# A change to a kernel

A Trainium2 kernel in Tile. Each change is traced through the code before it is run; then its result is given, and at the end why.

## The inputs

From the reference program:

~~~python
kernel_name = 'mk_adaln_d1_jaxref_r8_a389e4'
~~~

The reference program's inputs, by name, type and shape:

~~~text
L0_attn_x: float32 [16, 512, 128]
L0_attn_wq: float32 [128, 128]
L0_attn_bq: float32 [128]
L0_attn_wk: float32 [128, 128]
L0_attn_bk: float32 [128]
L0_attn_wv: float32 [128, 128]
L0_attn_bv: float32 [128]
L0_attn_wo: float32 [128, 128]
L0_attn_bo: float32 [128]
L0_ffn_gate_w: float32 [8, 128]
L0_ffn_w1: float32 [8, 128, 128]
L0_ffn_w2: float32 [8, 128, 128]
L0_ffn_w3: float32 [8, 128, 128]
L0_ffn_w1s: float32 [1, 128, 128]
L0_ffn_w2s: float32 [1, 128, 128]
L0_ffn_w3s: float32 [1, 128, 128]
L0_c: float32 [16, 128]
L0_wmod: float32 [128, 768]
~~~

## The kernel

This version passes the check below.

~~~python
import math
from contextlib import ExitStack
import numpy as np
import concourse.bass as bass
import concourse.tile as tile
from concourse import mybir
from concourse._compat import with_exitstack
F32 = mybir.dt.float32
BF16 = mybir.dt.bfloat16
I32 = mybir.dt.int32
AF = mybir.ActivationFunctionType
ALU = mybir.AluOpType
AX = mybir.AxisListType
PSUM = bass.MemoryType.PSUM
DRAM = bass.MemoryType.DRAM
P = 128
B, S, D = 16, 512, 128
H, DH, WINDOW = 16, 8, 32
E = 8
NT = S // P
QB = 64
NB = S // QB
QM = 32
KM = QM + 2 * WINDOW
U = 128
NU = S // U
G, J = 4, 4
SP = S + 2 * WINDOW
EPS = 1e-5
SCALE = DH ** -0.5
NEG = -1e30
GROUPS = (3, 3, 3, 3, 2)
SORTED = sum(GROUPS)
MAX_T = 4 * max(GROUPS)
QUAD = 4
def quads_of(nb):
    return -(-(2 * nb * NT + E - 1) // QUAD)
MAX_R = QUAD * quads_of(max(GROUPS))
@with_exitstack
def adaln_block(ctx: ExitStack, tc: tile.TileContext, x, wq, bq, wk, bk, wv, bv, wo, bo,
                gate_w, w1, w2, w3, w1s, w2s, w3s, c, wmod, k_wide, k_onehot, out):
    nc = tc.nc
    const = ctx.enter_context(tc.tile_pool(name="const", bufs=1))
    dram = ctx.enter_context(tc.tile_pool(name="dram", bufs=1, space=DRAM))
    x_p = ctx.enter_context(tc.tile_pool(name="x", bufs=6))
    wk_p = ctx.enter_context(tc.tile_pool(name="wk", bufs=3))
    def mm(o, lhsT, rhs, start=True, stop=True):
        nc.tensor.matmul(o, lhsT, rhs, start=start, stop=stop)
    small = const.tile([27, D], F32, name="small")
    nc.scalar.dma_start(out=small[0:16, :], in_=c)
    setup = ctx.enter_context(tc.tile_pool(name="setup", bufs=1))
    wmod_sb = wk_p.tile([P, QUAD, 3 * D], F32, tag="wg", name="wmod_sb", bufs=3).rearrange("p k c -> p (k c)")[:, 0 : 6 * D]
    nc.scalar.dma_start(out=wmod_sb, in_=wmod)
    n_first = 140
    wide_1 = const.tile([P, n_first], F32, name="wide_1")
    nc.sync.dma_start(out=wide_1, in_=k_wide[:, 0:n_first])
    ident = wide_1[:, 0:128]
    rank = wide_1[:, 128:136]
    head_of_row = wide_1[:, 136:140]
    xs = {}
    def load_x(b):
        if b < B:
            xs[b] = x_p.tile([P, NT, D], F32, tag="x", name=f"x{b}")
            nc.sync.dma_start(out=xs[b], in_=x[b].rearrange("(t p) d -> p t d", p=P))
    load_x(0)
    w_in_all = wk_p.tile([P, QUAD, D], F32, tag="xg", name="w_in", bufs=3)
    w_in = [w_in_all[:, n, :] for n in range(4)]
    nc.scalar.dma_start(out=w_in[0], in_=wq)
    nc.sync.dma_start(out=w_in[1], in_=wk)
    for n, v in enumerate((bq, bk)):
        nc.scalar.dma_start(out=small[24 + n : 25 + n, :], in_=v.unsqueeze(0))
    nc.sync.dma_start(out=small[16:24, :], in_=gate_w)
    nc.sync.dma_start(
        out=small[26:27, :].rearrange("o (n g c) -> o n g c", n=2, g=G),
        in_=bv.unsqueeze(0).rearrange("o (g n c) -> o n g c", n=2, g=G),
    )
    nc.sync.dma_start(out=w_in[2], in_=wv)
    packed = const.tile([P, k_onehot.shape[1]], BF16, name="packed")
    nc.sync.dma_start(out=packed, in_=k_onehot)
    ident_bf = packed[:, 0:128]
    query_of = packed[:, 128:256]
    band_m = packed[:, 256 : 256 + 3 * 4 * KM].rearrange("p (v i k) -> p v i k", v=3, i=4)
    n0 = 256 + 12 * KM
    band_w = packed[:, n0 : n0 + 2 * P].rearrange("p (h k) -> p h k", h=2)
    n0 += 2 * P
    add_w = packed[:, n0 : n0 + 3 * P].rearrange("p (v k) -> p v k", v=3)
    n0 += 3 * P
    pieces_0 = packed[:, n0 : n0 + 512]
    n0 += 512
    before = packed[:, n0 : n0 + P]
    n0 += P
    ones = packed[:, n0 : n0 + P]
    n0 += P
    onehot = packed[0 : 3 * E, n0 : n0 + E * P].rearrange("p (e k) -> p e k", e=E)
    load_x(1)
    wide_2 = const.tile([P, k_wide.shape[1] - n_first], F32, name="wide_2")
    nc.sync.dma_start(out=wide_2, in_=k_wide[:, n_first:])
    upto = wide_2[:, 0:64].rearrange("p (e k) -> p e k", e=E)
    count = wide_2[:, 64:192]
    full = wide_2[:, 192:208]
    load_x(2)
    nc.sync.dma_start(out=w_in[3], in_=wo)
    bo_rows = setup.tile([B, D], F32, name="bo_rows")
    nc.sync.dma_start(out=bo_rows, in_=bo.unsqueeze(0).to_broadcast([B, D]))
    ws_sb = const.tile([P, 3, D], F32, name="ws_sb")
    w1s_sb, w3s_sb, w2s_sb = (ws_sb[:, n, :] for n in range(3))
    experts = dram.tile([E, P, 3 * D], F32, name="experts")
    apart = const.tile([1, 1], F32, name="apart")
    zero = const.tile([P, D], F32, name="zero")
    neg_half = const.tile([P, NT], F32, name="neg_half")
    NPC = 5
    pieces_of = [const.tile([P, 4, G, 32], BF16, name=f"pieces{n}") for n in range(NPC)]
    NVO = 3
    v_own_of = [const.tile([P, 2, 4 * 8 * 32 + 16], F32, name=f"v_own{n}") for n in range(NVO)]
    smallT = const.tile([P, 27], F32, name="smallT")
    modT = const.tile([P, 6, B], F32, name="modT")
    wT = [const.tile([P, D], F32, name=f"wT{n}") for n in range(4)]
    wqT, wkT, wvT, woT = wT
    gate_wT = smallT[:, 16:24]
    bq_c, bk_c = (smallT[:, 24 + n : 25 + n] for n in range(2))
    mod_rows = dram.tile([B, 5, D], F32, name="mod_rows")
    def mod(m, b):
        return modT[:, m, b : b + 1]
    def rows_of(b, m0, m1, t):
        nc.sync.dma_start(
            out=t, in_=mod_rows[b : b + 1, m0:m1, :].rearrange("b m d -> b (m d)").to_broadcast([P, (m1 - m0) * D])
        )
    first_of = [sum(GROUPS[:g]) for g in range(len(GROUPS))] + list(range(SORTED, B))
    group_of = [g for g, nb in enumerate((*GROUPS, *[1] * (B - SORTED))) for _ in range(nb)]
    scores = [const.tile([P, nb * NT, E], F32, name=f"scores{g}") for g, nb in enumerate(GROUPS)]
    scores += [const.tile([P, NT, E], F32, name=f"scores_all{b}") for b in range(SORTED, B)]
    table = [dram.tile([MAX_R * P, D], F32, name=f"table{n}") for n in range(2)]
    result = [dram.tile([quads_of(nb) * QUAD * P, D], F32, name=f"result{g}") for g, nb in enumerate(GROUPS)]
    with ExitStack() as c1:
        act = c1.enter_context(tc.tile_pool(name="act", bufs=2))
        tiny = c1.enter_context(tc.tile_pool(name="tiny", bufs=4))
        ps_s = c1.enter_context(tc.tile_pool(name="ps_s", bufs=3, space=PSUM))
        ps_m = c1.enter_context(tc.tile_pool(name="ps_m", bufs=2, space=PSUM))
        def misc(name):
            return ps_m.tile([P, 512], F32, tag="m", name=name)
        def moments(b, name):
            stats = tiny.tile([P, NT, 6], F32, tag="stats", name=f"stats_{name}")
            mv = tiny.tile([P, NT, 2], F32, tag="mv", name=f"mv_{name}")
            for t in range(NT):
                nc.vector.bn_stats(stats[:, t, :], xs[b][:, t, :])
            for t in range(NT):
                nc.vector.bn_aggr(mv[:, t, :], stats[:, t, :])
            veps = tiny.tile([P, NT], F32, tag="veps", name=f"veps_{name}")
            rstd = tiny.tile([P, NT], F32, tag="rstd", name=f"rstd_{name}")
            shift = tiny.tile([P, NT], F32, tag="shift", name=f"shift_{name}")
            nc.gpsimd.tensor_scalar_add(veps, mv[:, :, 1], EPS)
            nc.gpsimd.tensor_tensor(rstd, veps, neg_half, ALU.pow)
            nc.gpsimd.tensor_scalar_mul(shift, mv[:, :, 0], -1.0)
            nc.gpsimd.tensor_tensor(shift, shift, rstd, ALU.mult)
            return rstd, shift
        def normalized(b, name, rstd, shift):
            xn = wk_p.tile([P, NT, D], F32, tag="xn", name=f"xn_{name}", bufs=1)
            for t in range(NT):
                nc.scalar.activation(
                    xn[:, t, :], xs[b][:, t, :], AF.Identity, bias=shift[:, t : t + 1], scale=rstd[:, t : t + 1]
                )
            return xn
        def transposed_to(ps, src):
            for t in range(NT):
                nc.tensor.transpose(ps[:, t * P : (t + 1) * P], src[:, t, :], ident)
        def padded(tag, b):
            t = act.tile([P, SP], F32, tag=tag, name=f"{tag}_{b}")
            nc.gpsimd.memset(t[:, 0:WINDOW], 0.0)
            nc.gpsimd.memset(t[:, SP - WINDOW : SP], 0.0)
            return t
        def turned_once(n, w):
            ps = misc(f"w_{n}")
            nc.tensor.transpose(ps[:, 0:D], w, ident)
            nc.vector.tensor_copy(wT[n], ps[:, 0:D])
        def modulated(m0, m1):
            ps = misc(f"mod_{m0}")
            for m in range(m0, m1):
                mm(ps[:, (m - m0) * B : (m - m0 + 1) * B], wmod_sb[:, m * D : (m + 1) * D], smallT[:, 0:B])
            nc.vector.tensor_copy(modT[:, m0:m1, :].rearrange("p m b -> p (m b)"), ps[:, 0 : (m1 - m0) * B])
        def before_first():
            half = setup.tile([B, D], F32, name="half")
            nc.scalar.activation(half, small[0:16, :], AF.Tanh, scale=0.5)
            turned_once(0, w_in[0])
            turned_once(1, w_in[1])
            nc.vector.scalar_tensor_tensor(half, half, 1.0, small[0:16, :], ALU.add, ALU.mult)
            nc.vector.tensor_scalar_mul(small[0:16, :], half, 0.5)
            ps = misc("small")
            nc.tensor.transpose(ps[:, 0:27], small, ident[0:27, 0:27])
            nc.vector.tensor_copy(smallT, ps[:, 0:27])
            modulated(0, 2)
            nc.vector.tensor_scalar_add(modT[:, 1, :], modT[:, 1, :], 1.0)
            turned_once(2, w_in[2])
        def zero_but_ones(t):
            nc.gpsimd.memset(t, 0.0)
            nc.gpsimd.memset(
                t[:, :, 0 : 4 * 8 * 32].rearrange("p s (m c) -> p s m c", c=32)[:, :, :, DH : DH + 1], 1.0
            )
        def operands():
            for t in v_own_of[:2]:
                zero_but_ones(t)
            for t in pieces_of[:2]:
                nc.gpsimd.tensor_copy(t.rearrange("p i g r -> p (i g r)"), pieces_0)
        def more_operands():
            for t in pieces_of[2:]:
                nc.gpsimd.tensor_copy(t.rearrange("p i g r -> p (i g r)"), pieces_0)
            zero_but_ones(v_own_of[2])
            nc.gpsimd.memset(zero, 0.0)
        def gate(t, shape, name):
            mag = setup.tile(shape, F32, name=f"mag_{name}")
            nc.vector.scalar_tensor_tensor(mag, t, -1.0, t, ALU.mult, ALU.max)
            nc.vector.tensor_scalar_max(mag, mag, 0.25)
            sign = setup.tile(shape, F32, name=f"sign_{name}")
            nc.vector.tensor_scalar(sign, t, 0.0, 2.0, ALU.is_ge, ALU.mult)
            nc.vector.scalar_tensor_tensor(t, sign, -1.0, mag, ALU.add, ALU.mult)
        def before_second():
            for n, w in enumerate((w1s, w3s, w2s)):
                nc.sync.dma_start(out=ws_sb[:, n, :], in_=w[0])
            ps = misc("rows")
            mm(ps[0:B, :], smallT[:, 0:B], wmod_sb[:, 2 * D : 6 * D])
            rows = wk_p.tile([P, QUAD, 3 * D], F32, tag="wg", name="setup_rows", bufs=3).rearrange("p k c -> p (k c)")[0:B, 0 : 5 * D]
            rows = rows.rearrange("b (m d) -> b m d", d=D)
            nc.vector.tensor_copy(rows[:, 0, :], ps[0:B, 0:D])
            nc.vector.tensor_copy(rows[:, 2:5, :].rearrange("p m d -> p (m d)"), ps[0:B, D : 4 * D])
            nc.vector.tensor_scalar_add(rows[:, 3, :], rows[:, 3, :], 1.0)
            for m in (0, 4):
                gate(rows[:, m, :], [B, D], f"rows{m}")
            yield
            wo_pairs = wk_p.tile([P, QUAD, D], F32, tag="xg", name="wo_pairs", bufs=3)[:, 0, :]
            nc.vector.tensor_copy(
                wo_pairs.rearrange("p (n g c) -> p n g c", n=2, g=G),
                w_in[3].rearrange("p (g n c) -> p n g c", n=2, g=G),
            )
            turned_once(3, wo_pairs)
            bv_c = setup.tile([P, B], F32, name="bv_c")
            nc.vector.tensor_copy(bv_c, smallT[:, 26:27].to_broadcast([P, B]))
            ps = misc("bo")
            mm(ps[0:B, 0:D], bv_c, wT[3])
            nc.vector.tensor_tensor(rows[:, 1, :], ps[0:B, 0:D], bo_rows, ALU.add)
            nc.vector.tensor_tensor(rows[:, 1, :], rows[:, 1, :], rows[:, 0, :], ALU.mult)
            nc.sync.dma_start(out=mod_rows[:, :, :], in_=rows)
            yield
            modulated(5, 6)
            gate(modT[:, 5, :], [P, B], "cols")
        def experts_and_zeros():
            for n, w in enumerate((w1, w3, w2)):
                nc.sync.dma_start(out=experts[:, :, n * D : (n + 1) * D], in_=w)
                yield
            for t in table:
                for n in range(0, MAX_R, 8):
                    nc.sync.dma_start(
                        out=t.rearrange("(r p) d -> p r d", p=P)[:, n : n + 8, :],
                        in_=zero.unsqueeze(1).to_broadcast([P, 8, D]),
                    )
                    yield
        class Batch:
            pass
        def project(b):
            m = made[b] = Batch()
            stat = moments(b, f"a{b}")
            yield
            xn = normalized(b, f"a{b}", *stat)
            yield
            m.hT = hT = padded("hT", b)
            ps = misc(f"xnT_{b}")
            transposed_to(ps, xn)
            nc.scalar.activation(hT[:, WINDOW : WINDOW + S], ps, AF.Identity, bias=mod(0, b), scale=mod(1, b))
            yield
            ps = misc(f"q_{b}")
            mm(ps, wqT, hT[:, WINDOW : WINDOW + S])
            qT = wk_p.tile([P, S], F32, tag="qT", name=f"qT_{b}", bufs=1)
            nc.scalar.activation(qT, ps, AF.Identity, bias=bq_c)
            m.q_own = act.tile([P, S // QM, J, QM], F32, tag="q_own", name=f"q_own_{b}")
            def separate(j):
                scaled = nc.vector.tensor_scalar_mul if b == 0 and j % 2 else nc.scalar.mul
                scaled(m.q_own[:, :, j, :], qT.rearrange("p (i q) -> p i q", q=QM), head_of_row[:, j : j + 1])
            yield
            separate(0)
            separate(1)
            yield
            ps = misc(f"k_{b}")
            mm(ps, wkT, hT[:, WINDOW : WINDOW + S])
            m.kT = kT = padded("kT", b)
            nc.scalar.activation(kT[:, WINDOW : WINDOW + S], ps, AF.Identity, bias=bk_c)
            separate(2)
            separate(3)
        def project_v(b):
            m = made[b]
            hT = m.hT
            m.v_own = []
            for half in range(2):
                ps = misc(f"v_{b}_{half}")
                for n in range(4):
                    i = half * 4 + n
                    mm(ps[:, n * D : (n + 1) * D], hT[:, i * QB : i * QB + P], wvT)
                t = v_own_of[(2 * b + half) % NVO]
                nc.scalar.copy(
                    t[:, :, 0 : 4 * 8 * 32].rearrange("p s (m c) -> p m s c", c=32)[:, :, :, 0:DH],
                    ps.rearrange("p (m s c) -> p m s c", s=2, c=DH),
                )
                m.v_own += [(t.rearrange("p s c -> p (s c)"), 8 * n) for n in range(4)]
                yield
        def edge(u):
            return 0 if u == 0 else 2 if u == NU - 1 else 1
        spare = []
        def score_banks(name):
            t = [ps_s.tile([P, 2, 512], F32, tag="s", name=f"{name}_{n}") for n in range(2)]
            return t, [t[g // 2][:, g % 2, :] for g in range(G)]
        def row_max(b, u, kT, q_own):
            neg = tiny.tile([P, 4, G], F32, tag="neg", name=f"neg_{b}_{u}")
            tiles, bank = score_banks(f"s_{b}_{u}")
            spare.append(tiles[1])
            for g in range(G):
                r = slice(32 * g, 32 * g + 32)
                mm(bank[g][:, 0 : 4 * KM], query_of[r], band_m[r, edge(u)].rearrange("p i k -> p (i k)"),
                   stop=False)
            for i in range(4):
                n = 4 * u + i
                for g in range(G):
                    r = slice(32 * g, 32 * g + 32)
                    mm(bank[g][:, i * KM : (i + 1) * KM], q_own[r, n].rearrange("p j q -> p (j q)"),
                       kT[r, n * QM : n * QM + KM], start=False, stop=i == 3)
            for n in range(2):
                nc.vector.tensor_reduce(
                    neg[:, :, 2 * n : 2 * n + 2].rearrange("p i g -> p g i"),
                    tiles[n][:, :, 0 : 4 * KM].rearrange("p g (i k) -> p g i k", i=4),
                    AX.X, ALU.max, negate=True,
                )
            pieces = pieces_of[(b * NU + u) % NPC]
            for n in range(3):
                nc.gpsimd.tensor_copy(pieces[:, :, :, n], neg)
                if n < 2:
                    nc.gpsimd.tensor_tensor(neg, neg, pieces[:, :, :, n], ALU.subtract)
            return pieces
        def shifts(b, u, pieces):
            ps = misc(f"neg_{b}_{u}")
            for i in range(4):
                mm(ps[:, i * P : (i + 1) * P], pieces[:, i].rearrange("p g r -> p (g r)"), ident_bf)
            sh = wk_p.tile([P, 512], BF16, tag="sh", name=f"sh_{b}_{u}")
            nc.scalar.copy(sh, ps)
            return sh
        def weights(b, u, kT, q_own, sh):
            tiles, bank = score_banks(f"t_{b}_{u}")
            rows = [slice(32 * g, 32 * g + 32) for g in range(G)]
            for h in range(2):
                for g in range(G):
                    mm(bank[g].rearrange("p (a h c) -> p a h c", a=2, h=2)[:, :, h, :],
                       band_w[rows[g], h, :], query_of[rows[g]].unsqueeze(1).to_broadcast([32, 2, P]),
                       start=h == 0, stop=False)
            for a in range(2):
                for g in range(G):
                    k0 = (2 * u + a) * QB
                    mm(bank[g][:, a * 256 : (a + 1) * 256], kT[rows[g], k0 : k0 + P],
                       q_own[rows[g], 4 * u + 2 * a : 4 * u + 2 * a + 2].rearrange("p h j q -> p (h j q)"),
                       start=False, stop=False)
            for g in range(G):
                mm(bank[g], add_w[rows[g], edge(u), :], sh[rows[g]], start=False)
            w = wk_p.tile([P, G, 512], F32, tag="w", name=f"w_{b}_{u}", bufs=2)
            def exp(n):
                nc.scalar.activation(w[:, 2 * n : 2 * n + 2, :], tiles[n], AF.Exp, scale=SCALE)
            exp(0)
            return w, lambda: exp(1)
        def average(b, u, w, v_own):
            t = spare.pop() if spare else ps_s.tile([P, 2, 512], F32, tag="s", name=f"o_{b}_{u}")
            spare.clear()
            w = w.rearrange("p g (a h j q) -> p g a h j q", a=2, h=2, j=J)
            for a in range(2):
                c = slice(4 * KM + a * QB, 4 * KM + (a + 1) * QB)
                v, m0 = v_own[2 * u + a]
                for s in range(2):
                    for n in range(2):
                        for g in range(G):
                            k0 = s * 4 * 8 * 32 + (m0 + 2 * g + n) * 32
                            mm(t[32 * g : 32 * g + 32, n, c], v[:, k0 : k0 + 32], w[:, g, a, :, 2 * n + s, :],
                               start=s == 0, stop=s == 1)
            raw = wk_p.tile([P, 2, U], F32, tag="raw", name=f"raw_{b}_{u}", bufs=2)
            nc.scalar.copy(raw, t[:, :, 4 * KM : 4 * KM + U])
            return raw
        def divide(b, u, raw, o):
            ps = misc(f"raw_{b}_{u}")
            for n in range(2):
                nc.tensor.transpose(ps[:, n * P : (n + 1) * P], raw[:, n, :], ident)
            both = ps[:, 0 : 2 * P].rearrange("p (k c) -> p k c", c=16)
            rec = tiny.tile([P, H], F32, tag="rec", name=f"rec_{b}_{u}", bufs=2)
            nc.vector.reciprocal(rec, both[:, :, DH])
            nc.vector.tensor_tensor(
                o[:, u, :].rearrange("p (k c) -> p k c", c=DH), both[:, :, 0:DH],
                rec.unsqueeze(2).to_broadcast([P, H, DH]), ALU.mult,
            )
        def load_rows(b):
            m = made[b]
            m.rows = wk_p.tile([P, 5, D], F32, tag="mb", name=f"mb_{b}", bufs=2)
            rows_of(b, 0, 5, m.rows.rearrange("p m d -> p (m d)"))
        def prepare(b):
            m = made[b]
            m.woT = wk_p.tile([P, D], F32, tag="wog", name=f"wog_{b}", bufs=2)
            nc.gpsimd.tensor_tensor(m.woT, woT, m.rows[:, 0, :], ALU.mult)
            nc.gpsimd.tensor_tensor(xs[b], xs[b], m.rows[:, 1, :].unsqueeze(1).to_broadcast([P, NT, D]), ALU.add)
        def finish(b):
            m = made[b]
            mb = m.rows[:, 2:5, :]
            ps = misc(f"oT_{b}")
            transposed_to(ps, m.o)
            oT = wk_p.tile([P, S], F32, tag="oT", name=f"oT_{b}", bufs=1)
            nc.scalar.copy(oT, ps)
            yield
            ps = misc(f"y_{b}")
            for t in range(NT):
                mm(ps[:, t * D : (t + 1) * D], oT[:, t * P : (t + 1) * P], m.woT)
            flat = xs[b].rearrange("p t d -> p (t d)")
            nc.vector.tensor_tensor(flat, ps, flat, ALU.add)
            stat = moments(b, f"f{b}")
            yield
            xn = normalized(b, f"f{b}", *stat)
            yield
            h2 = h2_of[b] = wk_p.tile([P, NT, D], F32, tag="h2", name=f"h2_{b}", bufs=4)
            for m, op in ((1, ALU.mult), (0, ALU.add)):
                nc.vector.tensor_tensor(h2, xn if m else h2, mb[:, m, :].unsqueeze(1).to_broadcast([P, NT, D]), op)
            yield
            ps = misc(f"h2T_{b}")
            transposed_to(ps, h2)
            h2T = h2T_of[b] = wk_p.tile([P, S], F32, tag="h2T", name=f"h2T_{b}", bufs=2)
            nc.scalar.copy(h2T, ps)
            yield
            ps = misc(f"lg_{b}")
            for t in range(NT):
                mm(ps[:, t * E : (t + 1) * E], h2T[:, t * P : (t + 1) * P], gate_wT)
            n = b - first_of[group_of[b]]
            nc.scalar.copy(
                scores[group_of[b]][:, n * NT : (n + 1) * NT, :].rearrange("p t e -> p (t e)"),
                ps[:, 0 : NT * E],
            )
            if b >= SORTED:
                routes[group_of[b]] = scores_of(b)
                return
            yield
            h = gated(f"sh_{b}", lambda o, w: mm(o, w, h2T), w1s_sb, w3s_sb)
            yield
            ps = misc(f"ys_{b}")
            for t in range(NT):
                mm(ps[:, t * D : (t + 1) * D], h[:, t * P : (t + 1) * P], w2s_sb)
            y = wk_p.tile([P, S], F32, tag="y", name=f"ysg_{b}", bufs=2)
            nc.vector.tensor_tensor(
                y.rearrange("p (t d) -> p t d", d=D), ps.rearrange("p (t d) -> p t d", d=D),
                mb[:, 2, :].unsqueeze(1).to_broadcast([P, NT, D]), ALU.mult,
            )
            nc.vector.tensor_tensor(flat, flat, y, ALU.add)
            nc.sync.dma_start(out=out[b].rearrange("(t p) d -> p t d", p=P), in_=xs[b])
            yield
        h2_of, h2T_of = {}, {}
        def gated(name, both, w_silu, w_mul):
            t = ps_s.tile([P, 2, 512], F32, tag="s", name=f"uv_{name}")
            both(t[:, 0, :], w_silu)
            both(t[:, 1, :], w_mul)
            a = wk_p.tile([P, 512], F32, tag="g", name=f"g_{name}", bufs=2)
            nc.scalar.activation(a, t[:, 0, :], AF.Tanh, scale=0.5)
            nc.vector.scalar_tensor_tensor(a, a, 1.0, t[:, 0, :], ALU.add, ALU.mult)
            h = wk_p.tile([P, 512], F32, tag="h", name=f"h_{name}", bufs=2)
            nc.vector.scalar_tensor_tensor(h, a, 0.5, t[:, 1, :], ALU.mult, ALU.mult)
            return h
        def choices(new, sc, n, top, one):
            def bc(t):
                return t.unsqueeze(2).to_broadcast([P, n, E])
            def best(p, k):
                m = top[:, k, :]
                nc.vector.tensor_reduce(m, p, AX.X, ALU.max)
                eq = new("r_eq", ["n", E])
                nc.vector.tensor_tensor(eq, p, bc(m), ALU.is_equal)
                nc.vector.tensor_tensor(eq, eq, rank.unsqueeze(1).to_broadcast([P, n, E]), ALU.mult)
                first = new("r_first", ["n"])
                nc.vector.tensor_reduce(first, eq, AX.X, ALU.max)
                one.append(new(f"r_one{k}", ["n", E]))
                nc.vector.tensor_tensor(one[k], eq, bc(first), ALU.is_equal)
            m = new("r_m", ["n"])
            nc.vector.tensor_reduce(m, sc, AX.X, ALU.max)
            nc.vector.tensor_tensor(sc, sc, bc(m), ALU.subtract)
            yield
            nc.scalar.activation(sc, sc, AF.Exp)
            yield
            tot = new("r_tot", ["n"])
            nc.vector.tensor_reduce(tot, sc, AX.X, ALU.add)
            nc.vector.reciprocal(tot, tot)
            nc.vector.tensor_tensor(sc, sc, bc(tot), ALU.mult)
            best(sc, 0)
            yield
            rest = new("r_rest", ["n", E])
            nc.vector.scalar_tensor_tensor(rest, one[0], -2.0, sc, ALU.mult, ALU.add)
            best(rest, 1)
        def maker(n, nr, g):
            def new(tag, shape, dtype=F32, bufs=1):
                most = math.prod({"n": MAX_T, "r": MAX_R}.get(k, k) for k in shape)
                shape = [{"n": n, "r": nr}.get(k, k) for k in shape]
                t = tiny.tile([P, most], dtype, tag=tag, name=f"{tag}_{g}", bufs=bufs)[:, 0 : math.prod(shape)]
                if len(shape) == 1:
                    return t
                names = "abc"[: len(shape)]
                return t.rearrange(
                    f"p ({' '.join(names)}) -> p {' '.join(names)}", **{x: k for x, k in zip(names[1:], shape[1:])}
                )
            return new
        scores_T = {}
        def scores_of(b):
            sc = scores[group_of[b]]
            new = maker(NT, 1, group_of[b])
            one = []
            yield from choices(new, sc, NT, new("r_top", [2, "n"], bufs=3), one)
            nc.vector.tensor_tensor(one[0], one[0], one[1], ALU.add)
            nc.vector.tensor_tensor(sc, sc, one[0], ALU.mult)
            p = tiny.tile([P, NT, 3, E], BF16, tag="r_pieces", name=f"r_pieces_{b}", bufs=2)
            for k in range(3):
                nc.vector.tensor_copy(p[:, :, k, :], sc)
                if k < 2:
                    nc.vector.tensor_tensor(sc, sc, p[:, :, k, :], ALU.subtract)
            yield
            ps = misc(f"scT_{b}")
            for t in range(NT):
                mm(ps[0 : 3 * E, t * P : (t + 1) * P], p[:, t].rearrange("p k e -> p (k e)"), ident_bf)
            sT = tiny.tile([3 * E, S], BF16, tag="scT", name=f"scT_{b}", bufs=2)
            nc.scalar.copy(sT, ps[0 : 3 * E, :])
            yield
            scores_T[b] = sT
        def route(g):
            nb, b0 = GROUPS[g], first_of[g]
            n, nr, n_e = nb * NT, quads_of(nb) * QUAD, 4 * nb
            sc = scores[g]
            new = maker(n, nr, g)
            r = sorts[g] = Batch()
            r.top = new("r_top", [2, "n"], bufs=3)
            one = []
            yield from choices(new, sc, n, r.top, one)
            mk = new("r_mk", ["n", E], BF16)
            nc.vector.tensor_tensor(mk, one[0], one[1], ALU.add)
            cnt = new("r_cnt", [E])
            nc.vector.tensor_reduce(cnt, mk.rearrange("p n e -> p e n"), AX.X, ALU.add)
            cnt_b = new("r_cntb", [E], BF16)
            nc.vector.tensor_copy(cnt_b, cnt)
            yield
            yield
            ps = misc(f"rk_{g}")
            mm(ps[:, 0 : n * E], before, mk.rearrange("p n e -> p (n e)"), stop=n == 1)
            for k in range(1, n):
                mm(ps[:, k * E : n * E], ones, mk[:, 0 : n - k].rearrange("p n e -> p (n e)"), start=False, stop=k == n - 1)
            mm(ps[:, 256 : 256 + E], ones, cnt_b)
            cmp_ = new("r_cmp", [E, 16])[:, :, 0:n_e]
            nc.vector.tensor_tensor(
                cmp_, ps[:, 256 : 256 + E].unsqueeze(2).to_broadcast([P, E, n_e]),
                full[:, 0:n_e].unsqueeze(1).to_broadcast([P, E, n_e]), ALU.is_gt,
            )
            tiles = new("r_tiles", [E])
            nc.vector.tensor_reduce(tiles, cmp_, AX.X, ALU.add)
            sq = new("r_sq", [E, E])
            nc.vector.tensor_tensor(sq, upto, tiles.unsqueeze(1).to_broadcast([P, E, E]), ALU.mult)
            ends = new("r_ends", [E])
            nc.vector.tensor_reduce(ends, sq, AX.X, ALU.add)
            start = new("r_start", [E])
            nc.vector.tensor_tensor(start, ends, tiles, ALU.subtract)
            slot = new("r_slot", ["n", E])
            nc.vector.scalar_tensor_tensor(
                slot, start.unsqueeze(1).to_broadcast([P, n, E]), float(P),
                ps[:, 0 : n * E].rearrange("p (n e) -> p n e", e=E), ALU.mult, ALU.add,
            )
            yield
            pos = new("r_pos", [2, "n"])
            for k in range(2):
                nc.vector.tensor_tensor(one[k], one[k], slot, ALU.mult)
                nc.vector.tensor_reduce(pos[:, k, :], one[k], AX.X, ALU.add)
            r.pos = new("r_posi", [2, "n"], I32, bufs=5)
            nc.vector.tensor_copy(r.pos, pos)
            past = new("r_past", ["r", E - 1])
            nc.vector.tensor_tensor(
                past, ends[:, 0 : E - 1].unsqueeze(1).to_broadcast([P, nr, E - 1]),
                count[:, 0:nr].unsqueeze(2).to_broadcast([P, nr, E - 1]), ALU.is_le,
            )
            expert = new("r_expert", ["r"])
            nc.vector.tensor_reduce(expert, past, AX.X, ALU.add)
            r.expert = new("r_experti", ["r"], I32, bufs=3)
            nc.vector.tensor_copy(r.expert, expert)
            scatters.append(scatter(g))
            yield
        def scatter(g):
            r = sorts[g]
            r.stored = []
            def scaled_rows(b, k):
                rows = wk_p.tile([P, NT, D], F32, tag="rows", name=f"rows_{b}_{k}", bufs=2)
                n0 = (b - first_of[g]) * NT
                nc.vector.tensor_tensor(
                    rows, h2_of[b], r.top[:, k, n0 : n0 + NT].unsqueeze(2).to_broadcast([P, NT, D]), ALU.mult
                )
                return rows
            todo = [(b, k) for b in range(first_of[g], first_of[g] + GROUPS[g]) for k in range(2)]
            ahead = scaled_rows(*todo[0])
            yield
            for i, (b, k) in enumerate(todo):
                rows, n0 = ahead, (b - first_of[g]) * NT
                for t in range(NT):
                    while t % 2 == 0 and not two_free():
                        yield
                    nc.gpsimd.memset(apart, 0.0)
                    stored = nc.gpsimd.indirect_dma_start(
                        out=table[g % 2][:, :],
                        out_offset=bass.IndirectOffsetOnAxis(ap=r.pos[:, k, n0 + t : n0 + t + 1], axis=0),
                        in_=rows[:, t, :], in_offset=None,
                    ).ins
                    tc.declare_no_dep(stored, group=f"stored{g}", reason="other rows")
                    tc.add_to_no_dep_group(f"stored{g}", stored)
                    r.stored.append(stored)
                if i + 1 < len(todo):
                    ahead = scaled_rows(*todo[i + 1])
            yield
        sorts, scatters = {}, []
        n_places, window = [0], []
        def two_free():
            if not window:
                return False
            raw = window.pop()
            if raw is not None:
                nc.gpsimd.tensor_copy(apart, raw[0:1, 0, 0:1])
            return True
        def fetch_rows(g, q):
            r = sorts[g]
            x = wk_p.tile([P, QUAD, D], F32, tag="xg", name=f"xg_{g}_{q}", bufs=3)
            load = nc.sync.dma_start(
                out=x, in_=table[g % 2].rearrange("(t p) d -> p t d", p=P)[:, q * QUAD : (q + 1) * QUAD, :]
            ).ins
            for stored in r.stored:
                tc.add_manual_dep(
                    load, stored.name,
                    mybir.DependencyInfo(mybir.DependencyClass.Sync, mybir.DependencyReason.DATA), reason="rows",
                )
            return x
        def fetch_weights(g, q):
            w = wk_p.tile([P, QUAD, 3 * D], F32, tag="wg", name=f"wg_{g}_{q}", bufs=3)
            for k in range(QUAD):
                s = q * QUAD + k
                e = nc.sync.value_load(sorts[g].expert[0:1, s : s + 1], min_val=0, max_val=E - 1)
                nc.sync.dma_start(out=w[:, k, :], in_=experts[bass.ds(e, 1)].rearrange("e p c -> p (e c)"))
            return w
        def turned(g, q, x):
            ps = misc(f"xT_{g}_{q}")
            transposed_to(ps, x)
            xT = wk_p.tile([P, 512], F32, tag="xT", name=f"xT_{g}_{q}", bufs=2)
            nc.scalar.copy(xT, ps)
            return xT
        def hidden(g, q, xT, w):
            def both(o, n):
                for k in range(QUAD):
                    mm(o[:, k * P : (k + 1) * P], w[:, k, n * D : (n + 1) * D], xT[:, k * P : (k + 1) * P])
            return gated(f"{g}_{q}", both, 0, 1)
        def outcome(g, q, h, w):
            ps = misc(f"ye_{g}_{q}")
            for k in range(QUAD):
                mm(ps[:, k * D : (k + 1) * D], h[:, k * P : (k + 1) * P], w[:, k, 2 * D : 3 * D])
            y = wk_p.tile([P, QUAD, D], F32, tag="ye", name=f"ye_{g}_{q}", bufs=2)
            nc.scalar.copy(y.rearrange("p k d -> p (k d)"), ps)
            nc.scalar.dma_start(
                out=result[g].rearrange("(t p) d -> p t d", p=P)[:, q * QUAD : (q + 1) * QUAD, :], in_=y
            )
        def combined(g, b):
            r = sorts[g]
            ys = []
            for k in range(2):
                y = None
                for t in range(NT):
                    while t % 2 == 0 and not two_free():
                        yield
                    if y is None:
                        y = wk_p.tile([P, NT, D], F32, tag="yg", name=f"yg_{b}_{k}", bufs=4)
                    s = (b - first_of[g]) * NT + t
                    nc.gpsimd.indirect_dma_start(
                        out=y[:, t, :], out_offset=None, in_=result[g][:, :],
                        in_offset=bass.IndirectOffsetOnAxis(ap=r.pos[:, k, s : s + 1], axis=0),
                    )
                ys.append(y)
            gb = wk_p.tile([P, D], F32, tag="gb", name=f"gb_{b}", bufs=2)
            rows_of(b, 4, 5, gb)
            xb = wk_p.tile([P, NT, D], F32, tag="xb", name=f"xb_{b}", bufs=2)
            x_dram = out[b].rearrange("(t p) d -> p t d", p=P)
            nc.sync.dma_start(out=xb, in_=x_dram)
            yield
            yield
            yield
            nc.vector.tensor_tensor(ys[0], ys[0], ys[1], ALU.add)
            nc.vector.tensor_tensor(ys[0], ys[0], gb.unsqueeze(1).to_broadcast([P, NT, D]), ALU.mult)
            nc.vector.tensor_tensor(xb, ys[0], xb, ALU.add)
            yield
            yield
            nc.sync.dma_start(out=x_dram, in_=xb)
        def combine(g):
            active, todo, n = [], list(range(first_of[g], first_of[g] + GROUPS[g])), 0
            while active or todo:
                if todo and n % 4 == 0:
                    active.append(combined(g, todo.pop(0)))
                n += 1
                active = [a for a in active if next(a, 0) is None]
                yield
        def scaled(b, e):
            if e == E:
                return h2T_of[b]
            ps = misc(f"b_{b}_{e}")
            mm(ps, onehot[:, e, :], scores_T[b])
            xe = wk_p.tile([P, S], F32, tag="rows", name=f"xe_{b}_{e}", bufs=2)
            nc.vector.tensor_tensor(xe, ps, h2T_of[b], ALU.mult)
            return xe
        def matrices(e):
            if e == E:
                return w1s_sb, w3s_sb, w2s_sb
            return [every[e // 4][:, e % 4, n * D : (n + 1) * D] for n in range(3)]
        def load_every(n):
            w = wk_p.tile([P, G, 512], F32, tag="w", name=f"every{n}", bufs=2)
            nc.sync.dma_start(out=w[:, :, 0 : 3 * D], in_=experts[4 * n : 4 * n + 4].rearrange("e p c -> p e c"))
            every.append(w)
        def added(b, e, h):
            mm(sums[b % 2], matrices(e)[2], h, start=e == E, stop=e == E - 1)
        def stored(b):
            y = wk_p.tile([P, S], F32, tag="y", name=f"ya_{b}", bufs=2)
            nc.scalar.mul(y, sums[b % 2], mod(5, b))
            yield
            ps = misc(f"yaT_{b}")
            for t in range(NT):
                nc.tensor.transpose(ps[:, t * P : (t + 1) * P], y[:, t * P : (t + 1) * P], ident)
            flat = xs[b].rearrange("p t d -> p (t d)")
            nc.vector.tensor_tensor(flat, ps, flat, ALU.add)
            nc.sync.dma_start(out=out[b].rearrange("(t p) d -> p t d", p=P), in_=xs[b])
        every, sums = [], []
        FETCH = 2
        stream = [(g, q) for g, nb in enumerate(GROUPS) for q in range(quads_of(nb))]
        fetched, in_a, in_b, combines = [], [], [], []
        n_fetched, n_done, n_sorted = [0], [0], [0]
        def fetch_some():
            while n_fetched[0] < len(stream) and len(fetched) < FETCH:
                g, q = stream[n_fetched[0]]
                if g >= n_sorted[0]:
                    return
                fetched.append((g, q, fetch_rows(g, q), fetch_weights(g, q), n_places[0]))
                n_fetched[0] += 1
        def beat_c():
            if in_b and n_places[0] - in_b[0][4] >= 2:
                g, q, h, w, _ = in_b.pop(0)
                outcome(g, q, h, w)
                n_done[0] += 1
                if q == quads_of(GROUPS[g]) - 1:
                    combines.append(combine(g))
        def beat_b():
            if in_a and n_places[0] - in_a[0][4] >= 3:
                g, q, xT, w, _ = in_a.pop(0)
                in_b.append((g, q, hidden(g, q, xT, w), w, n_places[0]))
        def beat_a():
            if fetched and n_places[0] - fetched[0][4] >= 6:
                g, q, x, w, _ = fetched.pop(0)
                in_a.append((g, q, turned(g, q, x), w, n_places[0]))
        def combining():
            while combines:
                if next(combines[0], 0) is None:
                    return
                combines.pop(0)
        def routing():
            for g, r in list(routes.items()):
                if next(r, 0) is None and g < len(GROUPS):
                    return
        def scattering():
            if scatters and next(scatters[0], 0) is not None:
                scatters.pop(0)
                n_sorted[0] += 1
        raw_of = []
        AHEAD = 3
        steps = [(b, u) for b in range(B) for u in range(NU)]
        made, maxima = {}, {}
        projects, values, finishes, routes = {}, {}, {}, {}
        def projecting(b):
            if b < B:
                if b not in projects:
                    projects[b] = project(b)
                    values[b] = project_v(b)
                next(projects[b], None)
        def projecting_v(b):
            if b < B:
                next(values[b], None)
        def finishing(b):
            if 0 <= b < B and b in finishes:
                next(finishes[b], None)
        def finished(b):
            if 0 <= b < SORTED and group_of[b] not in routes and b == first_of[group_of[b]] + GROUPS[group_of[b]] - 1:
                routes[group_of[b]] = route(group_of[b])
        places = {
            (0, 0): [lambda b: load_x(b + 3), lambda b: b or projecting(2)],
            (0, 1): [lambda b: late(beat_b, b), lambda b: finishing(b - 2)],
            (0, 2): [lambda b: late(beat_a, b), lambda b: finishing(b - 1), lambda b: projecting(b + 2)],
            (0, 3): [lambda b: late(beat_c, b), lambda b: finishing(b - 1)],
            (1, 0): [lambda b: projecting(b + 2)],
            (1, 1): [lambda b: beat_b()],
            (1, 2): [lambda b: beat_a(), lambda b: finishing(b - 2)],
            (1, 3): [lambda b: beat_c(), lambda b: b and load_rows(b), lambda b: finishing(b - 1),
                     lambda b: finishing(b - 1)],
            (2, 0): [lambda b: projecting_v(b + 1)],
            (2, 1): [lambda b: beat_b(), lambda b: finishing(b - 1)],
            (2, 2): [lambda b: beat_a(), lambda b: finishing(b - 1), lambda b: finished(b - 1)],
            (2, 3): [lambda b: beat_c(), lambda b: b or load_rows(b), lambda b: projecting(b + 2)],
            (3, 0): [lambda b: projecting_v(b + 1), lambda b: projecting(b + 2)],
            (3, 1): [lambda b: beat_b(), lambda b: prepare(b)],
            (3, 2): [lambda b: beat_a(), lambda b: projecting(b + 2)],
            (3, 3): [lambda b: beat_c(), lambda b: projecting(b + 3)],
        }
        def late(beat, b):
            if b >= B - 3:
                beat()
        def between(b, u, n):
            for f in places.get((u, n), []):
                f(b)
            if n != 1 or b == B - 1:
                routing()
            if n == 0 and raw_of:
                window[:] = [None, raw_of[-1]]
                scattering()
                combining()
                window.clear()
            elif n == 3:
                combining()
            n_places[0] += 1
            fetch_some()
        def look_ahead(n):
            if n < len(steps):
                b, u = steps[n]
                maxima[b, u] = row_max(b, u, made[b].kT, made[b].q_own)
        def transposed(n):
            if n < len(steps):
                maxima[steps[n]] = shifts(*steps[n], maxima[steps[n]])
        def divided(step, raw):
            b, u = step[0:2]
            divide(b, u, raw, made[b].o)
            if u == NU - 1:
                finishes[b] = finish(b)
        with tc.manual_schedule():
            nc.gpsimd.memset(neg_half, -0.5)
            projecting(0)
            before_first()
            operands()
            for _ in range(5):
                projecting(0)
            look_ahead(0)
            projecting(1)
            projecting_v(0)
            projecting_v(0)
            look_ahead(1)
            projecting(1)
            more_operands()
            transposed(0)
            projecting(1)
            look_ahead(2)
            projecting(1)
            once = before_second()
            copies = experts_and_zeros()
            spare.clear()
            pending = None
            for n, (b, u) in enumerate(steps):
                m = made[b]
                if u == 0:
                    m.o = act.tile([P, NT, D], F32, tag="o", name=f"o_{b}")
                w, other_half = weights(b, u, m.kT, m.q_own, maxima.pop((b, u)))
                if pending is not None:
                    raw = average(*pending)
                    raw_of[:] = [raw]
                transposed(n + 1)
                other_half()
                between(b, u, 0)
                if n == 0:
                    projecting(1)
                between(b, u, 1)
                if n == 0:
                    projecting(1)
                if pending is not None:
                    divided(pending, raw)
                look_ahead(n + AHEAD)
                between(b, u, 2)
                if n < 3:
                    next(once, None)
                next(copies, None)
                between(b, u, 3)
                pending = (b, u, w, m.v_own)
            beat_c()
            beat_b()
            divided(pending, average(*pending))
            for n in range(2):
                load_every(n)
            units = [(b, e) for b in range(SORTED, B) for e in (E, *range(E))]
            t = ps_s.tile([P, 2, 512], F32, tag="s", name="sums")
            sums += [t[:, n, :] for n in range(2)]
            x_next = h_last = None
            stores = []
            def tick():
                for b in range(B - 3, B):
                    finishing(b)
                routing()
                window[:] = [None, None]
                scattering()
                combining()
                window.clear()
                n_places[0] += 2
                fetch_some()
            while units or x_next or h_last or stores or len(stream) > n_done[0] or combines:
                tick()
                beat_a()
                stores = [r for r in stores if next(r, 0) is None]
                x_now, x_next = x_next, None
                if units and units[0][0] in h2T_of and (units[0][1] == E or units[0][0] in scores_T):
                    x_next = (*units[0], scaled(*units.pop(0)))
                beat_b()
                h_now = None
                if x_now:
                    b, e, xe = x_now
                    h_now = b, e, gated(f"all_{b}_{e}", lambda o, n: mm(o, matrices(e)[n], xe), 0, 1)
                tick()
                beat_c()
                if h_last:
                    added(*h_last)
                    if h_last[1] == E - 1:
                        stores.append(stored(h_last[0]))
                h_last = h_now
            assert n_done[0] == len(stream) and not combines
def _constants():
    import ml_dtypes
    p = np.arange(P)
    head_of_row = (p[:, None] % 32) // DH == np.arange(J)
    rank = np.broadcast_to(8.0 - np.arange(E), (P, E))
    wide = np.concatenate(
        [
            np.eye(P),
            rank,
            head_of_row,
            np.broadcast_to(np.tril(np.ones((E, E))).reshape(1, -1), (P, E * E)),
            np.broadcast_to(np.arange(P), (P, P)),
            np.broadcast_to(np.arange(16) * P, (P, 16)),
        ],
        1,
    ).astype(np.float32)
    query_of = p[:, None] % 32 == p % 32
    q, k = p[:, None] % 32, np.arange(KM)
    near = (k >= q) & (k <= q + 2 * WINDOW)
    band_m = np.broadcast_to(near[:, None, None, :], (P, 3, 4, KM)).copy()
    band_m[:, 0, 0] &= k >= WINDOW
    band_m[:, 2, 3] &= k < QM + WINDOW
    q, k = np.arange(QB)[:, None], p
    near = (k >= q) & (k <= q + 2 * WINDOW)
    band_w = np.tile(np.where(near, 0.0, NEG).reshape(2, 32, P).transpose(1, 0, 2), (G, 1, 1))
    add_w = np.zeros((G, 32, 3, P))
    add_w[:, 0:3] = 1.0
    add_w[:, 3, 0] = np.where(k < WINDOW, NEG, 0.0)
    add_w[:, 4, 2] = np.where(k >= P - WINDOW, NEG, 0.0)
    pieces_0 = np.zeros((P, 4, G, 32))
    pieces_0[:, 0:2, :, 3] = 1.0
    pieces_0[:, 2:4, :, 4] = 1.0
    onehot = np.zeros((P, E, P))
    onehot[: 3 * E] = np.tile(np.eye(E), (3, 1))[:, :, None]
    packed = np.concatenate(
        [
            np.eye(P),
            query_of,
            np.where(band_m, 0.0, NEG).reshape(P, -1),
            band_w.reshape(P, -1),
            add_w.reshape(P, -1),
            pieces_0.reshape(P, -1),
            np.triu(np.ones((P, P)), 1),
            np.ones((P, P)),
            onehot.reshape(P, -1),
        ],
        1,
    ).astype(ml_dtypes.bfloat16)
    return np.ascontiguousarray(wide), np.ascontiguousarray(packed)
_INS = ["L0_attn_x", "L0_attn_wq", "L0_attn_bq", "L0_attn_wk", "L0_attn_bk", "L0_attn_wv",
        "L0_attn_bv", "L0_attn_wo", "L0_attn_bo", "L0_ffn_gate_w", "L0_ffn_w1", "L0_ffn_w2",
        "L0_ffn_w3", "L0_ffn_w1s", "L0_ffn_w2s", "L0_ffn_w3s", "L0_c", "L0_wmod"]
def kernel(**inputs):
    import concourse.bacc as _bacc
    from concourse.bass_utils import run_bass_kernel_spmd as _run
    nc = _bacc.Bacc("TRN2", target_bir_lowering=False, num_devices=1)
    arrays, args = {}, []
    given = [(n, inputs[n]) for n in _INS]
    given += zip(("k_wide", "k_onehot"), _constants())
    for name, a in given:
        a = np.ascontiguousarray(a)
        arrays[f"in_{name}_dram"] = a
        args.append(
            nc.dram_tensor(f"in_{name}_dram", a.shape, mybir.dt.from_np(a.dtype), kind="ExternalInput").ap()
        )
    args.append(nc.dram_tensor("out_0_dram", (B, S, D), F32, kind="ExternalOutput").ap())
    with tile.TileContext(nc) as tc:
        adaln_block(tc, *args)
    r = _run(nc, [arrays], core_ids=[0])
    return r.results[0]["out_0_dram"]
~~~

## The check

Each version is built for the chip and then run in the instruction-level simulator with its race detector on. The run must end, and the outputs must be finite and agree with the reference within bounds. A version can fail by a data race, a semaphore race, a deadlock, NaN or inf, wrong values, a read of memory that it has not written, or a refusal by the build. The simulator fills memory that was never written with NaN and refuses most reads of bytes that still belong to an earlier tile. Tile gives a tile its slot at its first write; tiles of one tag take their slots in the order in which the code first writes them, while other ready work may be reordered; a deadlock over slots is found when the kernel is built. The race detector takes semaphore waits and drains, with what follows from them, as order. Queue order serves between TensorE's matmuls and transposes, except in the row-tile case below; on another engine it does not order a compute instruction's write after an earlier compute instruction's read, whatever the distance. It also counts as data races, when nothing orders them, two engines on one PSUM bank and 32-partition quadrant, reads included; two matmuls from different row tiles of one tiling mode into one bank and quadrant; and two Pool instructions in which different Q7 cores both read or both write the same 16 partitions, the cores being counted from each operand's start partition. A wait on an engine's compute instruction covers its earlier compute instructions. Most reads of SBUF or PSUM bytes last written under another tensor's name are refused, padding included.

## Change 1, to the kernel above

~~~diff
--- before.py
+++ after.py
@@ -511,6 +511,7 @@
                 if k < 2:
                     nc.vector.tensor_tensor(sc, sc, p[:, :, k, :], ALU.subtract)
             yield
+            yield
             ps = misc(f"scT_{b}")
             for t in range(NT):
                 mm(ps[0 : 3 * E, t * P : (t + 1) * P], p[:, t].rearrange("p k e -> p (k e)"), ident_bf)
@@ -672,7 +673,7 @@
                 ys.append(y)
             gb = wk_p.tile([P, D], F32, tag="gb", name=f"gb_{b}", bufs=2)
             rows_of(b, 4, 5, gb)
-            xb = wk_p.tile([P, NT, D], F32, tag="xb", name=f"xb_{b}", bufs=2)
+            xb = wk_p.tile([P, NT, D], F32, tag="xb", name=f"xb_{b}", bufs=3)
             x_dram = out[b].rearrange("(t p) d -> p t d", p=P)
             nc.sync.dma_start(out=xb, in_=x_dram)
             yield
@@ -683,15 +684,15 @@
             nc.vector.tensor_tensor(xb, ys[0], xb, ALU.add)
             yield
             yield
-            nc.sync.dma_start(out=x_dram, in_=xb)
-        def combine(g):
-            active, todo, n = [], list(range(first_of[g], first_of[g] + GROUPS[g])), 0
-            while active or todo:
-                if todo and n % 4 == 0:
-                    active.append(combined(g, todo.pop(0)))
-                n += 1
-                active = [a for a in active if next(a, 0) is None]
-                yield
+            yield
+            nc.scalar.dma_start(out=x_dram, in_=xb)
+        waiting, active, calls = [], [], [0]
+        def combining():
+            if waiting and calls[0] >= apart_by[0]:
+                active.append(combined(*waiting.pop(0)))
+                calls[0] = 0
+            calls[0] += 1
+            active[:] = [a for a in active if next(a, 0) is None]
         def scaled(b, e):
             if e == E:
                 return h2T_of[b]
@@ -720,10 +721,10 @@
             flat = xs[b].rearrange("p t d -> p (t d)")
             nc.vector.tensor_tensor(flat, ps, flat, ALU.add)
             nc.sync.dma_start(out=out[b].rearrange("(t p) d -> p t d", p=P), in_=xs[b])
-        every, sums = [], []
+        every, sums, apart_by = [], [], [4]
         FETCH = 2
         stream = [(g, q) for g, nb in enumerate(GROUPS) for q in range(quads_of(nb))]
-        fetched, in_a, in_b, combines = [], [], [], []
+        fetched, in_a, in_b = [], [], []
         n_fetched, n_done, n_sorted = [0], [0], [0]
         def fetch_some():
             while n_fetched[0] < len(stream) and len(fetched) < FETCH:
@@ -738,7 +739,7 @@
                 outcome(g, q, h, w)
                 n_done[0] += 1
                 if q == quads_of(GROUPS[g]) - 1:
-                    combines.append(combine(g))
+                    waiting.extend((g, b) for b in range(first_of[g], first_of[g] + GROUPS[g]))
         def beat_b():
             if in_a and n_places[0] - in_a[0][4] >= 3:
                 g, q, xT, w, _ = in_a.pop(0)
@@ -747,11 +748,6 @@
             if fetched and n_places[0] - fetched[0][4] >= 6:
                 g, q, x, w, _ = fetched.pop(0)
                 in_a.append((g, q, turned(g, q, x), w, n_places[0]))
-        def combining():
-            while combines:
-                if next(combines[0], 0) is None:
-                    return
-                combines.pop(0)
         def routing():
             for g, r in list(routes.items()):
                 if next(r, 0) is None and g < len(GROUPS):
@@ -875,9 +871,11 @@
                 next(copies, None)
                 between(b, u, 3)
                 pending = (b, u, w, m.v_own)
+            apart_by[0] = 2
+            raw = average(*pending)
+            beat_b()
+            divided(pending, raw)
             beat_c()
-            beat_b()
-            divided(pending, average(*pending))
             for n in range(2):
                 load_every(n)
             units = [(b, e) for b in range(SORTED, B) for e in (E, *range(E))]
@@ -895,7 +893,7 @@
                 window.clear()
                 n_places[0] += 2
                 fetch_some()
-            while units or x_next or h_last or stores or len(stream) > n_done[0] or combines:
+            while units or x_next or h_last or stores or len(stream) > n_done[0] or waiting or active:
                 tick()
                 beat_a()
                 stores = [r for r in stores if next(r, 0) is None]
@@ -908,13 +906,13 @@
                     b, e, xe = x_now
                     h_now = b, e, gated(f"all_{b}_{e}", lambda o, n: mm(o, matrices(e)[n], xe), 0, 1)
                 tick()
-                beat_c()
                 if h_last:
                     added(*h_last)
                     if h_last[1] == E - 1:
                         stores.append(stored(h_last[0]))
+                beat_c()
                 h_last = h_now
-            assert n_done[0] == len(stream) and not combines
+            assert n_done[0] == len(stream)
 def _constants():
     import ml_dtypes
     p = np.arange(P)
~~~

### Trace

1. Hunks, in the diff's order:
 - `scores_of` gains one `yield` before its `scT_` matmuls; it touches tag `r_pieces` and PSUM tag `m`.
 - Tag `xb` goes from 2 to 3 slots of 2048 B.
 - `combined` gains a third `yield`, and its store to `out[b]` moves from the sync queue to the scalar queue.
 - `combine(g)` becomes a global `combining()` with `waiting`, `active`, `calls` and `apart_by`; tags `yg`, `gb` and `xb` are used under the new spacing.
 - `beat_c` extends `waiting`; `combines` goes away.
 - After the steps the order is `average`, `beat_b`, `divided`, `beat_c`; tags `raw`, `s`, `h`.
 - In the tail loop `beat_c` moves after `added`; tag `h`. The loop condition and the assertion change.

2. Space: does the extra 2048 B fit?
 - `wk` in KiB: wg 18, xg 6, xn 2, qT 2, sh 3, w 16, raw 2, mb 5, wog 1, oT 2, h2 8, h2T 4, y 4, g 4, h 4, rows 4, xT 4, ye 4, yg 8, gb 1, xb 6. That is 108 KiB, or 110592 B.
 - `x`: 12288. `act`: 4608 + 4608 + 16384 + 4096 = 29696.
 - `const`: small 512, wide_1 576, packed 7680, wide_2 832, ws 1536, apart 32, zero 512, neg_half 32, pieces 5120, v_own 24960, smallT 128, modT 384, wT 2048, scores 1536 + 256 + 256. That is 46400.
 - `setup` with every name separate: 3264. `tiny`, with 32-byte padding, `scT` 2048 and `r_past` 896 included: 9216.
 - The total is 211456 B. The Trainium skill's SBUF page gives about 208 KiB usable, 212992 B. It fits with about 1,400 B over. PSUM is untouched: `s` 3×2 banks and `m` 2 banks make 8.

3. Extra yield in `scores_of`: does a held tile lose its slot? Across the yield only `p` is live, with `bufs=2`, for b = 14 and 15. `one` and `sc` have no later read in this generator. `units[0][0] in scores_T` makes `scaled` wait for the later assignment. This closes.

4. Names: `combining` reads `apart_by[0]`, defined below it, but the first call comes inside the steps. `waiting.extend(...)` mutates, so it needs no nonlocal, and its generator is consumed at once with the current `g`. No remaining line uses `combines`.

5. `combined` in the main loop: can overlapping generators overrun `yg`?
 - At n == 0 `window` is `[None, raw]`, two pops. A generator takes both for one `k` (t = 0 and t = 2), and at the next `k` it yields. So A does k = 0 at call c−2 and k = 1 at call c, since n == 3 calls have an empty window.
 - `scatter` also takes pops in pairs, or none at its first yield and its return, so no generator is left with a single pop.
 - A then yields at c, c+1, c+2, does its adds at c+3, yields at c+3, c+4, c+5, and stores at c+6.
 - B gathers at c+2 and c+4, C from c+6. C's first `yg` is the fifth tile and takes A's slot; A's adds were emitted at c+3. `xb` loads fall at c, c+4, c+8, so two are live.
 - Starvation by `scatter` piles generators up in `active`, but `y` is made only after a pop and the list keeps its order, so spacing after starvation is the same.

6. `combined` in the tail, `apart_by[0] = 2`: each tick gives two pops, so A does k = 0 at c−1, k = 1 at c; B at c+1, c+2; C at c+3, c+4; D at c+5, c+6.
 - `yg`: C's k = 0 at c+3 needs one of A's two tiles to be freed. A's add, mult and add are also at c+3, and `[a for a in active if next(a, 0) is None]` runs A before C, so the reads come first. Three live pairs never coexist.
 - `gb`: loads at c, c+2, c+4 over two slots; A's read at c+3 precedes C's load at c+4.
 - `xb`: loads at c, c+2, c+4, c+6. A's store is at c+6, before D's load in the same call. Three slots exactly suffice; two would have put C's load at c+4 before A's store.

7. Store on the scalar queue: is the operand legal, and is it ordered after its producer and the old contents? It is a plain SBUF to DRAM copy with equal dtypes, which the skill's DMA page allows from ACT. The load `xb <- x_dram` and the store touch the same `out[b]` on different queues. The adds read the loaded `xb`, so the store waits for the vector add, which waits for the load. `finish`'s earlier store to `out[b]` is a write that the load must follow, and Tile tracks those bytes with semaphores; nothing here declares no-dep.

8. Could the ACT queue now block in a cycle? The store at c+6 waits for adds emitted three calls earlier, and those wait for gathers, `gb` and `xb` loads, all emitted earlier. In the tail, three ticks back is before the current iteration's vector work, so ACT does not stand behind a vector instruction stalled on `h`. Step 9 tests that stall.

9. Tag `h`, two slots, in the tail. Per iteration i: hq_i from `beat_b`, ha_i from `gated("all_…")`. `added(*h_last)` reads ha_{i−1} after ha_i is written in code. Four allocations hq_{i−1}, ha_{i−1}, hq_i, ha_i put ha_i on ha_{i−1}'s slot, so the vector write of ha_i must wait for a matmul later in code. Is that a cycle?
 - PE's queue between ha_i's gating matmuls and `added` holds only the second tick's work. Its work is `finish(15)`'s matmuls: `y_15` reads `oT` and `m.woT`, `lg_15` reads `h2T` and `gate_wT`, all written in an earlier tick. None needs vector work queued behind ha_i's write.
 - `added` itself needs ha_{i−1}, already written, and the `sums` bank, a held `s` tile. So PE reaches it and frees the slot.
 - The change puts `added` before `outcome`, so the freeing read is earlier than before. `outcome` reads hq_i, also already written; nothing stalls on it before hq_{i+1}, which comes after it in code.

10. The reorder after the steps: `average(*pending)` allocates an `s` tile since the last `look_ahead` calls add no `spare`; `raw` copies it out at once, so `beat_b`'s `uv_` tile finds slots. `beat_b` needs a distance of 3; an entry made by `beat_a` in the last (u, 2) place has distance 2, so it waits for the loop. `beat_c` needs distance 2 and cannot take an entry just made. `divided` still receives the right `raw`.

11. Termination: the loop runs while `waiting or active`; `calls[0]` rises each call and each tick supplies pops, so both empty. Every b below 14 enters `waiting` once, at the group's last quad, so all of `out` is updated once; values are unchanged in arithmetic. `result[g]` is one tile per group and `r_posi` has 5 slots for 5 groups, so overlap of groups overwrites neither.

12. Weighing: no fault was found. The riskiest new access is the fourth `xb` load in the tail at c+6, closed by A's store in the same `active` pass, with three slots. The second risk is space, with about 1,400 B left by the count. The forecast is that the version passes.

Verdict before the run: it passes the check (chance of passing: 85 in 100).

### Result

The version passed the check. It also gave the right result on a Trainium2 chip.

## Why change 1 passed

A near version deadlocked:

~~~text
DeadlockException: Deadlock detected!
Tile xb_8_12333 (needed by I-12334, InstDMACopy from kernel.py::677) is waiting for a slot of tag 'xb' of pool 'wk' (bufs=2); all of that tag's slots are held by xb_6_12071, xb_7_12202.
If the tiles on a line above must be live at the same time, raise bufs= for their tag or give some of them another tag.
  line 978, in kernel: with tile.TileContext(nc) as tc:
~~~

From that version to this one:

~~~diff
--- before.py
+++ after.py
@@ -512,4 +512,5 @@
                     nc.vector.tensor_tensor(sc, sc, p[:, :, k, :], ALU.subtract)
             yield
+            yield
             ps = misc(f"scT_{b}")
             for t in range(NT):
@@ -673,5 +674,5 @@
             gb = wk_p.tile([P, D], F32, tag="gb", name=f"gb_{b}", bufs=2)
             rows_of(b, 4, 5, gb)
-            xb = wk_p.tile([P, NT, D], F32, tag="xb", name=f"xb_{b}", bufs=2)
+            xb = wk_p.tile([P, NT, D], F32, tag="xb", name=f"xb_{b}", bufs=3)
             x_dram = out[b].rearrange("(t p) d -> p t d", p=P)
             nc.sync.dma_start(out=xb, in_=x_dram)
@@ -684,8 +685,9 @@
             yield
             yield
-            nc.sync.dma_start(out=x_dram, in_=xb)
+            yield
+            nc.scalar.dma_start(out=x_dram, in_=xb)
         waiting, active, calls = [], [], [0]
         def combining():
-            if waiting and calls[0] >= 4:
+            if waiting and calls[0] >= apart_by[0]:
                 active.append(combined(*waiting.pop(0)))
                 calls[0] = 0
@@ -720,5 +722,5 @@
             nc.vector.tensor_tensor(flat, ps, flat, ALU.add)
             nc.sync.dma_start(out=out[b].rearrange("(t p) d -> p t d", p=P), in_=xs[b])
-        every, sums = [], []
+        every, sums, apart_by = [], [], [4]
         FETCH = 2
         stream = [(g, q) for g, nb in enumerate(GROUPS) for q in range(quads_of(nb))]
@@ -870,7 +872,9 @@
                 between(b, u, 3)
                 pending = (b, u, w, m.v_own)
+            apart_by[0] = 2
+            raw = average(*pending)
+            beat_b()
+            divided(pending, raw)
             beat_c()
-            beat_b()
-            divided(pending, average(*pending))
             for n in range(2):
                 load_every(n)
@@ -903,9 +907,9 @@
                     h_now = b, e, gated(f"all_{b}_{e}", lambda o, n: mm(o, matrices(e)[n], xe), 0, 1)
                 tick()
-                beat_c()
                 if h_last:
                     added(*h_last)
                     if h_last[1] == E - 1:
                         stores.append(stored(h_last[0]))
+                beat_c()
                 h_last = h_now
             assert n_done[0] == len(stream)
~~~

The deciding place is `xb`. Call c the `combining` call in which a batch's last gathers and its `xb` load are emitted. Its store follows at c+6: three yields to the adds, then three more. In the tail `window[:] = [None, None]` gives two pops per tick, so one batch needs two ticks and loads can come at c, c+2, c+4, c+6. Three tiles are live at c+5. At c+6 the first batch's store is emitted before the fourth load, because `active` is walked in order. `bufs=3` is exactly enough for each store to be emitted before the load that reuses its slot.

The near version had `bufs=2` and two yields after the adds, so at that spacing its store came at c+5, after a third load at c+4. Its message fits: `xb_8` waits while `xb_6` and `xb_7` hold both slots. That load and the freeing store were both on `nc.sync`, the load first. The passing version also moves the store to `nc.scalar`; the two runs do not show whether the slot or the queue alone would have been enough.

Spacing of `calls[0] >= 4` did not prevent it. In the main loop pops come only every second call and loads stay four apart. Likely, scatters used the pops, batches piled up in `active`, and the tail drained them two ticks apart; the message does not show the pile-up.

The rule, from the code and the message: where `tc.manual_schedule()` fixes the order and the release of a slot and the load that reuses it go to one queue, the release must be emitted first. Across queues the reuse may be emitted first if the release does not wait on anything behind it, as with tag `h` in step 9.

The trace in hindsight. The forecast was right. Step 6 decided it: loads at c, c+2, c+4, c+6, store at c+6, "Three slots exactly suffice". Its remark that two slots would put the third load before the first store is what the near run shows, there with the store at c+5. Step 2 recounts to 211456 B, leaving about 1,400 B, and the build settles that doubt. Step 5's spacing of four calls holds for the main loop. Step 9's argument about `h` was reasoned on queue order without a run; the pass settles that no deadlock arises there. The chip result is stated separately from the simulator's.

To carry over. When a change lets generators overlap, count the emission call of each tile's load and last use at the fastest spacing that a backlog allows, not just at the nominal start interval. Then compare the number live with `bufs`, including the order within one call.
